# A change to a kernel

A Trainium2 kernel in raw Bass. Each change is traced through the code before it is run; then its result is given, and at the end why.

## The inputs

The reference program's inputs, by name, type and shape:

~~~text
x: float32 [6250, 256]
src: int32 [100000]
dst: int32 [100000]
L0_gnn_W: float32 [4, 64, 256]
L0_gnn_att: float32 [4, 128]
L0_mix_Wqkv: float32 [256, 768]
L0_mix_Wout: float32 [256, 256]
L0_mix_gamma: float32 [256]
L0_ffn_W_gat: float32 [256, 16]
L0_ffn_att_src: float32 [4, 4]
L0_ffn_att_dst: float32 [4, 4]
L0_ffn_b_gat: float32 [16]
L0_ffn_ln_gamma: float32 [16]
L0_ffn_ln_beta: float32 [16]
L0_ffn_W1: float32 [4, 256, 512]
L0_ffn_b1: float32 [4, 512]
L0_ffn_W2: float32 [4, 512, 256]
L0_ffn_b2: float32 [4, 256]
L0_ffn_edge_index: int32 [2, 131072]
~~~

## The kernel

This version passes the check below. Parts that the changes do not touch are left out, as marked.

~~~python
from contextlib import ExitStack
import concourse.bass as bass
from concourse import mybir
P = 128
N = 6250
NT = (N + P - 1) // P
NPAD = NT * P
LAST = N - (NT - 1) * P
D = 256
H = 4
EPS = 1e-5
NEG = -1.0e30
NOWHERE = 1 << 20
NS = NT + 1
MIX_HEADS, MIX_DIM = 8, 32
# ... lines 16 to 18 left out
V_ROW = 2 * (P + 1)
KV_EARLY = 39
# ... lines 21 to 37 left out
GNN = Graph("gnn", 100000, 784, 14, 256, 0.01, 28, 4, 4)
FFN = Graph("ffn", 131072, 1024, 16, 16, 0.2, 32, 2, 1)
# ... lines 40 to 63 left out
class Kernel:
# ... lines 65 to 69 left out
    def sb(self, stack, name, shape, dt=F32):
        return stack.enter_context(self.nc.sbuf_tensor(f"{self.part}_{name}", list(shape), dt))
    def several(self, stack, name, *shapes):
        sizes = [1] * len(shapes)
        for n, shape in enumerate(shapes):
            for d in shape[1:]:
                sizes[n] *= d
        whole, at, views = self.sb(stack, name, [P, sum(sizes)]), 0, []
        for shape, size in zip(shapes, sizes):
            view = whole[0:shape[0], at:at + size]
            if len(shape) == 3:
                view = view.rearrange("p (a b) -> p a b", b=shape[2])
            elif len(shape) == 4:
                view = view.rearrange("p (a b c) -> p a b c", b=shape[2], c=shape[3])
            views.append(view)
            at += size
        return views
    def ps(self, stack, name, shape, dt=F32):
        return stack.enter_context(self.nc.psum_tensor(f"{self.part}_{name}", list(shape), dt))
    def sem(self, stack, name):
        sem = self.nc.alloc_semaphore(f"{self.part}_{name}")
        if stack not in self.sems:
            self.sems[stack] = []
            stack.callback(self.clear_sems, stack)
        self.sems[stack].append(sem)
        return sem
# ... lines 96 to 98 left out
    def dram(self, name, shape, dt=F32):
        t = self.nc.dram_tensor(name, list(shape), dt, kind="Internal").ap()
        self.scratch[name] = t
        return t
    def setup(self):
# ... lines 104 to 109 left out
        self.tile_at = self.sb(keep, "tile_at", [P, NS])
        self.node_at = self.sb(keep, "node_at", [P, NS])
        self.ones_half = self.sb(keep, "ones_half", [P, 1], BF16)
        self.start_rows = {g.name: self.sb(keep, f"start_rows_{g.name}", [P, NT + 1, 1 + H]) for g in (GNN, FFN)}
        self.ed = {name: rows[:, 0:NT, 1:1 + H] for name, rows in self.start_rows.items()}
        self.seg_at = {g.name: self.sb(keep, f"seg_at_{g.name}", [P, NT + 1], I32) for g in (GNN, FFN)}
        self.end_at = {g.name: self.sb(keep, f"end_at_{g.name}", [P, NT], I32) for g in (GNN, FFN)}
        self.mend_at = {g.name: self.sb(keep, f"mend_at_{g.name}", [P, 1], I32) for g in (GNN, FFN)}
        self.whole_neg = {g.name: self.sb(keep, f"whole_neg_{g.name}", [P, 1]) for g in (GNN, FFN)}
        self.row_first = {g.name: self.sb(keep, f"row_first_{g.name}", [P, 1]) for g in (GNN, FFN)}
# ... lines 120 to 126 stand in the diff
        self.seg_dram = {g.name: self.dram(f"seg_{g.name}", [P * g.width, 1 + H]) for g in (GNN, FFN)}
        self.state_dram = {g.name: self.dram(f"state_{g.name}", [P * g.width + 1, g.state]) for g in (GNN, FFN)}
        ident, ones, lane, tile_at, node_at = self.ident, self.ones, self.lane, self.tile_at, self.node_at
        with ExitStack() as here:
            lane_i = self.sb(here, "lane_i", [P, P], I32)
            tile_i, node_i = self.sb(here, "tile_i", [P, NS], I32), self.sb(here, "node_i", [P, NS], I32)
            counted = self.sem(here, "counted")
            block = here.enter_context(nc.Block())
            @block.gpsimd
            def _(pool):
                pool.iota(lane_i[:, :], pattern=[[1, P]], base=0, channel_multiplier=0)
                pool.iota(tile_i[:, :], pattern=[[P, NS]], base=0, channel_multiplier=0)
                pool.iota(node_i[:, :], pattern=[[P, NS]], base=0, channel_multiplier=1).then_inc(counted, 1)
# ... lines 140 to 160 left out
    def search_few(self, g, stack):
        return self.sb(stack, f"few_{g.name}", [P, NS, g.width // g.sample])
    def search_parts(self, g, stack):
        S, B = g.width // g.sample, g.sample
# ... lines 165 to 170 left out
        (first_made, rows_counted, at_row_ready, samples_in, at_block_ready, blocks_in, base_ready, shifted,
         taken, places_ready) = (self.sem(stack, f"{name}_{n}") for n in names)
        class Steps:
            placed, next_taken = places_ready, taken
            def dve_first(dve, later):
                dve.tensor_scalar(bound[:, :], self.tile_at[:, :], -1.0, self.row_first[g.name][:, 0:1], ALU.mult, ALU.add)
                dve.drain()
                dve.tensor_tensor(later[:, :, :], self.lane[:, :].unsqueeze(1).to_broadcast([P, NS, P]),
                                  bound[:, :].unsqueeze(2).to_broadcast([P, NS, P]), ALU.is_gt).then_inc(first_made, 1)
            def pe_first(pe, later, out):
                pe.wait_ge(first_made, 1)
# ... lines 182 to 187 stand in the diff
                dve.drain()
                dve.tensor_copy(at_row[:, :], row[:, :]).then_inc(at_row_ready, 1)
            def pool_samples(pool, few):
                bound = pool.to_reg(P - 1)
                pool.wait_ge(at_row_ready, 1)
                for t in range(NS):
                    pool.indirect_dma_start(out=few[:, t, :], out_offset=None, in_=self.sample_dram[g.name][:, :],
                                            in_offset=bass.IndirectOffsetOnAxis(ap=at_row[:, t:t + 1], axis=0),
                                            bounds_check=bound, oob_is_err=False).then_inc(samples_in, 16)
            def dve_blocks(dve, few):
                dve.wait_ge(samples_in, 16 * NS)
# ... lines 199 to 214 left out
            def dve_base(dve, few):
                dve.wait_ge(blocks_in, 16 * NS)
# ... lines 217 to 221 left out
            def pe_next(pe, out):
                pe.wait_ge(base_ready, 1)
                pe.matmul(out[:, 0:NT], self.next_node[:, :], base[:, 0:NT], start=True, stop=False)
                pe.matmul(out[:, 0:NT], self.next_tile[:, :], base[:, 1:NS], start=False, stop=True).then_inc(shifted, 1)
            def dve_places(dve, following):
                dve.drain()
                dve.wait_ge(shifted, 1)
# ... lines 229 to 246 left out
    def kv_parts(self, stack):
        v_row = self.sb(stack, "v_row", [P, 2, V_ROW])
        names = ("v_ones", "kv_made", "kv_taken", "pad_set")
        v_ones, kv_made, kv_taken, pad_set = (self.sem(stack, n) for n in names)
        v_out = [self.sem(stack, f"v_out{s}") for s in range(2)]
        xt, wqkv, K = self.xt_all, self.wqkv, self.X
        def columns(s):
            return v_row[:, s, :].rearrange("p (j c) -> p j c", j=2)
        class Steps:
            def dve_ones(dve):
                for s in range(2):
                    ins = dve.memset(columns(s)[:, :, P:P + 1], 1.0)
                ins.then_inc(v_ones, 1)
            def dve_pad(dve):
# ... lines 261 to 266 stand in the diff
                if t >= 2:
                    pe.wait_ge(kv_taken, t - 1)
                for k in range(2):
                    mm = pe.matmul(out[:, t % 2, :], xt[:, t, k, :], wqkv[:, k, D:3 * D], start=(k == 0), stop=(k == 1))
                mm.then_inc(kv_made, 1)
            def act_kv(act, t, made):
# ... lines 273 to 276 left out
                if t >= 2:
                    act.wait_ge(v_out[t % 2], 16 * (t // 2))
# ... lines 279 to 281 left out
                act.activation(K[0:rows, t, :], made[0:rows, t % 2, 0:D], ACT.Copy).then_inc(kv_taken, 1)
            def sp_v(sp, t):
                sp.wait_ge(kv_taken, t + 1)
                sp.dma_start(self.v_dram[t * P:(t + 1) * P, :], v_row[:, t % 2, :]).then_inc(v_out[t % 2], 16)
            def sp_end(sp):
                for s in range(2):
                    sp.wait_ge(v_out[s], 16 * ((NT + 1 - s) // 2))
        return Steps
    def sort_parts(self, stack):
        io = self.io
        W, HALF = FFN.width, FFN.width // 2
# ... lines 293 to 298 left out
        few = self.sb(stack, "few_keys", [P, W // FFN.sample])
        tp = self.ps(stack, "sort_tp", [P, 2, HALF])
        placed, loaded, ready, turned, back, sorted_ready, tables_out = \
            (self.sem(stack, f"sort_{n}") for n in ("placed", "loaded", "ready", "turned", "back", "sorted_ready", "tables_out"))
# ... lines 303 to 314 left out
        at, _ = turned_buffers()
        class Steps:
# ... lines 317 to 333 left out
            def dve_stages(dve):
# ... lines 335 to 386 left out
                for k in range(ROW_BITS + 1, top + 1):
# ... lines 388 to 396 left out
                    for bit in bits_here:
                        if bit == bits_here[0] or bit == 0:
                            for h in range(2):
                                if bit == bits_here[0]:
                                    dve.wait_ge(back, (n - 1) * 2 + h + 1)
                                ins = compare(now, half(h), 1 << bit)
                                if bit == 0:
                                    ins.then_inc(ready, 1)
# ... lines 405 to 439 left out
            def sp_tables(sp):
# ... lines 441 to 443 left out
                sp.dma_start(self.sample_dram["ffn"][:, :], few[:, :]).then_inc(tables_out, 16)
                sp.wait_ge(tables_out, 32)
        return Steps
    def project(self, kv, kv_done, parts):
        nc, io = self.nc, self.io
        ident = self.ident
        X, xt = self.X, self.xt_all
        full = GNN.edges // GNN.width
        LOADS = NT // 7
        with ExitStack() as here:
            dst_i, edges = self.sb(here, "dst_i", [P, GNN.width], I32), self.sb(here, "sorted_dst", [P, GNN.width])
            few = self.sb(here, "few_dst", [P, GNN.width // GNN.sample])
            later = self.sb(here, "later", [P, NS, P], BF16)
# ... lines 457 to 473 left out
            find, found_few = self.search_parts(GNN, here), self.search_few(GNN, here)
            tp, pz = self.ps(here, "tp", [P, 2, 512]), self.ps(here, "pz", [P, 2, 512])
            pkv = self.ps(here, "pkv", [P, 2, 512])
# ... lines 477 to 506 left out
            def _(sp):
# ... lines 508 to 512 left out
                def load_x(g):
                    a, tiles = g * 7, (7 if g < LOADS - 1 else 6)
# ... lines 515 to 591 left out
            def _(pe):
# ... lines 593 to 618 left out
                for what, n in plan():
# ... lines 620 to 623 left out
                    elif what == "kv":
                        if n == 0:
                            pe.wait_ge(find.next_taken, 1)
# ... lines 627 to 632 left out
            def _(act):
# ... lines 634 to 641 left out
                def copy_turned(t):
                    act.wait_ge(turned, t + 1)
                    act.activation(xt[:, t, :, :].rearrange("p k n -> p (k n)"), tp[:, t % 2, 0:D], ACT.Copy).then_inc(xt_ready, 1)
                def copy_z(t):
                    act.wait_ge(projected, t + 1)
# ... lines 647 to 652 left out
                for k in range(2):
                    act.activation(wz[:, k, 0:D], pz[:, k, 0:D], ACT.Copy)
                    ins = act.activation(wz[:, k, D:D + 2 * H], tp[:, k, 0:2 * H], ACT.Copy)
                ins.then_inc(w_ready, 1)
# ... lines 657 to 674 left out
            def _(dve):
# ... lines 676 to 691 left out
                dve.tensor_copy(few[:, :], edges[:, :].rearrange("p (s b) -> p s b", b=GNN.sample)[:, :, 0]).then_inc(dst_ready, 1)
# ... lines 693 to 723 left out
                for k in stages:
                    if k == ROW_BITS + 2 and next(stages) == k:
# ... lines 726 to 729 left out
                        for u in range(GNN.slots):
                            dve.tensor_copy(parts.idx[:, u, :], self.edge_src["gnn"][:, u * GNN.chunk:(u + 1) * GNN.chunk]) \
                               .then_inc(parts.idx_ready, 1)
# ... lines 733 to 743 left out
    def starts_parts(self, g, mine, pa, pb):
        W = g.width
# ... lines 746 to 748 left out
        (seg, same, last, chain, carry_in, lastt, ramp, row_at, until, joined, whole, diag, whole_row) = self.several(
            mine, "start_parts",
            [P, W, 1 + H],
            [P, W],
            [P, H],
            [H, P + 1],
# ... lines 755 to 766 left out
        seg_loaded, last_ready, spread, chained, turned, ramps, carry_taken = (self.sem(mine, n) for n in names)
        class Steps:
# ... lines 769 to 775 left out
            def sp_end(sp):
                sp.wait_ge(seg_loaded, 16)
            def dve_all(dve):
                dve.wait_ge(ramps, 1)
                dve.tensor_copy(ramp[:, :], ramp_i)
                dve.tensor_copy(row_at[:, :], row_i[:, :])
                dve.wait_ge(seg_loaded, 16)
                dve.tensor_scalar(neg[:, :], seg[:, :, 0], NEG, None, ALU.mult)
                dve.tensor_scalar(same[:, :], seg[:, :, 0], -1.0, 1.0, ALU.mult, ALU.add)
                dve.tensor_reduce(whole[:, :], seg[:, :, 0], AX, ALU.max)
                dve.drain()
                dve.tensor_scalar(whole[:, :], whole[:, :], -1.0, 1.0, ALU.mult, ALU.add)
                for h in range(H):
                    dve.tensor_tensor_scan(ed[:, h, :], same[:, :], seg[:, :, 1 + h], 0.0, ALU.mult, ALU.add)
                dve.drain()
                dve.tensor_copy(last[:, :], ed[:, :, W - 1])
                dve.tensor_scalar(whole_neg[:, :], whole[:, :], -NEG, NEG, ALU.mult, ALU.add)
                dve.tensor_scalar(diag[:, :], ident[:, :], whole[:, 0:1], None, ALU.mult)
                dve.drain()
                dve.sem_inc(last_ready, 1)
                dve.tensor_tensor(ramp[:, :], ramp[:, :], seg[:, :, 0], ALU.mult)
                dve.tensor_scalar(joined[:, :], seg[:, 0, 0:1], -1.0, 1.0, ALU.mult, ALU.add)
                dve.drain()
                dve.tensor_reduce(until[:, :], ramp[:, :], AX, ALU.min)
                dve.drain()
                dve.tensor_tensor(until[:, :], until[:, :], row_at[:, :], ALU.add)
                dve.drain()
                dve.tensor_scalar(until[:, :], until[:, :], -float(NOWHERE), None, ALU.add)
                dve.drain()
                dve.tensor_tensor(until[:, :], until[:, :], joined[:, :], ALU.mult)
                dve.drain()
                dve.tensor_scalar(self.mend_at[g.name][:, :], until[:, :], float(NOWHERE), None, ALU.add)
                dve.wait_ge(spread, 1)
                dve.tensor_copy(whole_row[:, :], pb[0:H, :])
                dve.tensor_copy(lastt[:, :], pa[0:H, :])
                dve.memset(chain[:, 0:1], 0.0)
                dve.drain()
                dve.tensor_tensor_scan(chain[:, 1:P + 1], whole_row[:, :], lastt[:, :], 0.0, ALU.mult, ALU.add).then_inc(chained, 1)
                dve.wait_ge(turned, 1)
                dve.tensor_copy(carry_in[:, :], pa[:, 0:H]).then_inc(carry_taken, 1)
                dve.drain()
                for h in range(H):
                    dve.tensor_tensor_scan(ed[:, h, :], same[:, :], seg[:, :, 1 + h], carry_in[:, h:h + 1], ALU.mult, ALU.add)
            def pe_last(pe):
                pe.wait_ge(last_ready, 1)
                pe.transpose(pa[0:H, :], last[:, :], ident[:, :])
                pe.matmul(pb[0:H, :], ones[:, 0:H], diag[:, :], start=True, stop=True).then_inc(spread, 1)
            def pe_chain(pe):
                pe.wait_ge(chained, 1)
                pe.transpose(pa[:, 0:H], chain[:, 0:P], ident[0:H, 0:H]).then_inc(turned, 1)
        return Steps
# ... lines 827 to 844 stand in the diff
                begun.pool_ramps(pool)
                find.pool_samples(pool, few)
# ... lines 847 to 870 stand in the diff
                mm.then_inc(k_turned, 1)
                pe.wait_ge(k_diag, 1)
# ... lines 873 to 878 stand in the diff
                    kv.act_kv(act, t, pkv)
                for g in range(groups):
                    act.wait_ge(shifted, g + 1)
                    part = K[:, g * 7:(g + 1) * 7, :]
                    act.activation(part, part, ACT.Exp).then_inc(k_exp, 1)
            @block.vector
# ... lines 885 to 892 stand in the diff
                    kv.dve_taken(dve, t)
                    dve.tensor_tensor(km[:, :], km[:, :], K[:, t, :], ALU.max)
                dve.drain()
                dve.sem_inc(km_ready, 1)
                dve.wait_ge(k_turned, 1)
                dve.tensor_reduce(kcol[:, :], tp[:, :, 0:P], AX, ALU.max)
                dve.drain()
                for k in range(2):
                    ins = dve.tensor_scalar(kdiag[:, k, :], ident[:, :], kcol[:, k:k + 1], None, ALU.mult)
                ins.then_inc(k_diag, 1)
                dve.wait_ge(k_spread, 1)
                dve.tensor_copy(kmax[:, :], spread[:, 0, 0:D])
                dve.drain()
# ... lines 906 to 912 stand in the diff
            idx = self.sb(stack, "idx", [P, g.slots, g.chunk], I32)
            idx_ready, gather_begun = self.sem(sems, "idx_ready"), self.sem(sems, "gather_begun")
            gathered = [self.sem(sems, f"gathered{s}") for s in range(g.slots)]
        return Parts
    def first_gathers(self, pool, parts, bound, c):
        pool.wait_ge(parts.idx_ready, c + 1)
        pool.sem_inc(parts.gather_begun, 1)
        for t in range(GNN.chunk):
            pool.indirect_dma_start(
                out=parts.got[:, c, t, :], out_offset=None, in_=self.row_dram["gnn"][:, :],
                in_offset=bass.IndirectOffsetOnAxis(ap=parts.idx[:, c, t:t + 1], axis=0),
                bounds_check=bound, oob_is_err=False).then_inc(parts.gathered[c], 16)
    def chunk_parts(self, g, stack, fin, finm, parts):
        W, T, C, R, S, K = g.width, g.chunk, g.cols, g.row, g.state, g.per_head
        Q, KQ, SLOTS = g.passes, g.per_head // g.passes, g.slots
# ... lines 928 to 930 left out
        (e, m, dl, pm) = self.several(
            stack, "chunk_parts",
            [P, H, T],
            [P, 2, H, T + 1],
            [P, H, T + 1],
            [P, H, T])
# ... lines 937 to 947 left out
        logits_ready, w_ready, r_ready, weighed, scanned, carried, m_taken, rows_ready = (self.sem(stack, n) for n in names)
        idx_ready, gather_begun, gathered = parts.idx_ready, parts.gather_begun, parts.gathered
        last_weighed = self.sem(stack, "last_weighed")
        stored = [self.sem(stack, f"stored{s}") for s in range(2)]
# ... lines 952 to 956 left out
        class Steps:
            def pool_gather(pool, bound, c, i, u):
                pool.wait_ge(idx_ready, c + 1)
                if not first(i):
                    pool.wait_ge(weighed, c - (SLOTS - 1))
                    if g is GNN:
                        pool.wait_ge(last_weighed, c - (SLOTS - 1))
# ... lines 964 to 998 left out
            def act_exps(act, c, u):
                s = u % 2
                act.wait_ge(logits_ready, c + 1)
                act.activation(w[:, :, :], pm[:, :, :], ACT.Exp).then_inc(w_ready, 1)
# ... lines 1003 to 1008 left out
                act.activation(idx[:, u, :], src[:, bass.ds((c + SLOTS) * T, T)], ACT.Copy).then_inc(idx_ready, 1)
            def dve_weigh(dve, c, u):
# ... lines 1011 to 1014 left out
                for h in range(H - 1 if g is GNN else H):
                    mine = got[:, u, :, h * K:(h + 1) * K]
                    ins = dve.tensor_tensor(of_head(h, s).rearrange("p q k t -> p t q k"), mine.rearrange("p t (q k) -> p t q k", q=Q),
                                            w[:, h, :].unsqueeze(2).unsqueeze(3).to_broadcast([P, T, Q, KQ]), ALU.mult)
                ins.then_inc(weighed, 1)
                dve.drain()
            def act_weigh(act, c, u):
                s, h = u % 2, H - 1
                act.wait_ge(r_ready, c + 1)
                for t in range(T):
                    ins = act.activation(of_head(h, s)[:, :, :, t], got[:, u, t, h * K:(h + 1) * K].rearrange("p (q k) -> p q k", q=Q),
                                         ACT.Copy, scale=y[:, s, C + h, t + 1:t + 2])
                ins.then_inc(last_weighed, 1)
            def dve_scan(dve, c, s):
# ... lines 1029 to 1033 left out
                for q in range(Q):
                    a, b = q * RC, (q + 1) * RC + (H if q == Q - 1 else 0)
                    some = y[:, s, a:b, :].rearrange("p c t -> p (c t)")
                    ins = dve.tensor_tensor_scan(some, r[s][:, 0:b - a, :].rearrange("p c t -> p (c t)"), some, 0.0, ALU.mult, ALU.add)
                ins.then_inc(scanned, 1)
# ... lines 1039 to 1042 left out
            def act_rows(act, c, i, s):
# ... lines 1044 to 1053 left out
                for q in range(Q):
                    of_pass = y[:, s, q * RC:(q + 1) * RC, 1:T + 1].rearrange("p (h k) t -> p h k t", h=H)
                    ins = act.activation(out[:, q, :, :, :], of_pass, ACT.Copy)
                ins.then_inc(rows_ready, 1)
# ... lines 1058 to 1060 left out
            def sp_end(sp):
                for s in range(2):
                    sp.wait_ge(stored[s], 16 * (g.chunks // 2))
# ... lines 1064 to 1068 left out
    def carry(self, g, fin, finm, nodes=None):
        nc = self.nc
        C, S, K = g.cols, g.state, g.per_head
        ident, ones, whole_neg, state_dram = self.ident, self.ones, self.whole_neg[g.name], self.state_dram[g.name]
        with ExitStack() as mine:
            groups = [(a, min(a + P, C)) for a in range(0, C, P)] + [(C, C + H)]
# ... lines 1075 to 1088 left out
            ends, parts = self.several(mine, "mend_parts", [P, S], [P, 2, H])
            mend_at = self.mend_at[g.name]
            pa, pb, pc = (self.ps(mine, n, [P, 512]) for n in ("pa", "pb", "pc"))
            names = ("sel_made", "diag_ready", "spread", "max_ready", "f_ready", "f_turned", "fin_ready", "fin_turned", "run_ready",
                     "run_turned", "ends_clear", "ends_in", "parts_ready", "parts_exp", "mended", "ends_out")
            (sel_made, diag_ready, spread, max_ready, f_ready, f_turned, fin_ready, fin_turned, run_ready, run_turned,
             ends_clear, ends_in, parts_ready, parts_exp, mended, ends_out) = (self.sem(mine, n) for n in names)
# ... lines 1096 to 1118 left out
            def _(pe):
# ... lines 1120 to 1125 left out
                pe.transpose(pc[:, H:2 * H], f1[:, :], ident[0:H, 0:H]).then_inc(f_turned, 1)
# ... lines 1127 to 1133 left out
                pe.wait_ge(run_ready, len(groups))
# ... lines 1135 to 1142 left out
            def _(dve):
# ... lines 1144 to 1173 left out
                dve.tensor_tensor(fin[:, C:C + H], fin[:, C:C + H], f1c[:, :], ALU.mult).then_inc(fin_ready, 1)
# ... lines 1175 to 1186 left out
                for n, state in enumerate((ends, table)):
                    by_head = state[:, 0:C].rearrange("p (h k) -> p h k", k=K)
                    dve.tensor_tensor(by_head, by_head, heads(parts[:, n, :], K), ALU.mult)
                    dve.tensor_tensor(state[:, C:C + H], state[:, C:C + H], parts[:, n, :], ALU.mult)
                dve.drain()
                dve.tensor_tensor(ends[:, 0:C + H], ends[:, 0:C + H], table[:, 0:C + H], ALU.add).then_inc(mended, 1)
            @block.scalar
            def _(act):
                act.wait_ge(max_ready, 1)
                act.activation(f0[:, :], f0[:, :], ACT.Exp)
# ... lines 1197 to 1222 stand in the diff
                [P, 2, D + 6],
# ... lines 1224 to 1235 stand in the diff
            def in_quads(eng, head, tail, step):
                for c in range(head * 4):
                    step(c, c // 4, c % 4, c // 2)
                with eng.Fori(head, tail) as b:
                    for u in range(4):
                        step(b * 4 + u, b, u, b * 2 + u // 2)
                for c in range(tail * 4, quads * 4):
                    step(c, c // 4, c % 4, c // 2)
            def has(c, lag, last=NT - 1):
                return not isinstance(c, int) or 0 <= c - lag <= last
            def by_head(ap):
                return ap.rearrange("p (h d) -> p h d", d=MIX_DIM)
            def each(ap):
                return ap.unsqueeze(2).to_broadcast([P, MIX_HEADS, MIX_DIM])
# ... lines 1250 to 1252 left out
            def _(pool):
                bound = pool.to_reg(NPAD - 1)
                def step(c, b, u, i):
                    if not (isinstance(c, int) and c < GATHERED_EARLY):
                        edge.pool_gather(pool, bound, c, b, u)
                in_quads(pool, 1, quads, step)
            @block.sync
# ... lines 1260 to 1279 stand in the diff
                            sp.wait_ge(projected, c - 5)
                        t = c - 2
                        sp.dma_start(xt[:, (u + 2) % 4, :], self.xt_dram[bass.ds(t, 1), :, :].rearrange("a p f -> p (a f)")) \
                          .then_inc(xt_in[(u + 2) % 4], 16)
                    if has(c, LAG):
                        sp.wait_ge(measured, c - LAG + 1)
                        sp.dma_start(self.mix_dram[rows_of(c - LAG), :], out[:, 1 - s, :]).then_inc(mix_out[1 - s], 16)
                in_quads(sp, 3, 12, step)
                edge.sp_end(sp)
                sp.wait_ge(w_in, 32)
                for s in range(2):
# ... lines 1291 to 1306 stand in the diff
                pe.wait_ge(ctxt_ready, 1)
                pe.wait_ge(w_in, 32)
                for j in range(2):
                    mm = pe.matmul(pm[:, j * D:(j + 1) * D], ctxt[:, j, :], wout[:, j, :], start=True, stop=True)
                mm.then_inc(cw_made, 1)
                def project_q(t, slot, loads):
                    pe.wait_ge(xt_in[slot], loads)
                    if not first(t):
                        pe.wait_ge(q_shifted, t)
                    for k in range(2):
                        mm = pe.matmul(pq[:, 0:D], xt[:, slot, k * P:(k + 1) * P], wq[:, k, :], start=(k == 0), stop=(k == 1))
                    mm.then_inc(projected, 1)
                def tile(t, slot, loads, more):
# ... lines 1320 to 1322 left out
                    if first(t):
                        pe.wait_ge(cw_ready, 1)
# ... lines 1325 to 1341 left out
            def _(act):
                def copy_turned(t):
# ... lines 1344 to 1346 left out
                    act.activation(qt[:, :], pm[:, 0:D], ACT.Copy).then_inc(qt_ready, 1)
                def copy_out(t, s, i):
# ... lines 1349 to 1351 left out
                    act.activation(out[:, s, 0:D], pm[:, D:2 * D], ACT.Copy).then_inc(out_ready, 1)
                def step(c, b, u, i):
# ... lines 1354 to 1357 left out
                    if has(c, LAG):
                        t = c - LAG
                        act.wait_ge(q_shifted, t + 1)
                        act.activation(q[:, 1 - s, :], q[:, 1 - s, :], ACT.Exp).then_inc(q_exp, 1)
# ... lines 1362 to 1365 left out
                    if has(c, LAG + 1):
                        copy_out(c - LAG - 1, s, i - 4)
                    if isinstance(c, int) and c == LAG - 1:
                        act.wait_ge(ctx_turned, 1)
                        act.activation(ctxt[:, :, :].rearrange("p j c -> p (j c)"), pq[:, 0:D], ACT.Copy).then_inc(ctxt_ready, 1)
                        act.wait_ge(cw_made, 1)
                        act.activation(cw[:, :, :].rearrange("p j c -> p (j c)"), pm[:, :], ACT.Copy).then_inc(cw_ready, 1)
                in_quads(act, 3, quads, step)
                copy_turned(NT - 1)
                edge.act_rows(act, GNN.chunks - 1, GNN.chunks // 2 - 1, 1)
# ... lines 1376 to 1395 stand in the diff
                    dve.drain()
                    if not (isinstance(t, int) and t < 2):
                        dve.wait_ge(q_turned, t - 1)
                    dve.tensor_tensor(by_head(q[:, s, :]), by_head(pq[:, 0:D]), each(mx[:, :]), ALU.subtract).then_inc(q_shifted, 1)
                def normalise_q(t, s):
                    dve.wait_ge(q_exp, t + 1)
                    dve.tensor_reduce(sm[:, :], by_head(q[:, s, :]), AX, ALU.add)
                    dve.drain()
                    dve.reciprocal(sm[:, :], sm[:, :])
                    dve.drain()
                    dve.tensor_tensor(by_head(q[:, s, :]), by_head(q[:, s, :]), each(sm[:, :]), ALU.mult).then_inc(q_ready, 1)
# ... lines 1407 to 1411 left out
                def step(c, b, u, i):
                    s = u % 2
                    edge.dve_logits(dve, c, b, u)
                    if has(c, LAG):
                        shift_q(c - LAG, 1 - s)
                    if not first(c):
                        edge.dve_scan(dve, c - 1, 1 - s)
                    edge.dve_weigh(dve, c, u)
                    if has(c, LAG):
# ... lines 1421 to 1428 stand in the diff
                measure(NT - 2, 1, (NT - 2) // 2)
                measure(NT - 1, 0, (NT - 1) // 2)
    def node_loads(self, stack):
        io, G, X = self.io, 7, self.X
        groups = NT // G
        mix = self.sb(stack, "mix", [P, 2, G, D + 6])
        cleared = self.sem(stack, "cleared")
        x_in = [self.sem(stack, f"x_in{q}") for q in range(groups)]
        rows_in = [self.sem(stack, f"rows_in{s}") for s in range(2)]
        class Steps:
# ... lines 1439 to 1443 left out
            def sp_first(sp):
                for q in range(groups):
                    a, tiles = q * G, (G if q < groups - 1 else G - 1)
# ... lines 1447 to 1451 left out
                sp.dma_start(X[0:LAST, NT - 1, :], io["x"][(NT - 1) * P:N, :]).then_inc(x_in[groups - 1], 16)
# ... lines 1453 to 1455 left out
    def nodes_gnn(self, mean, rstd, find, nodes):
        nc, io = self.nc, self.io
        g = GNN
        C, S, K = g.cols, g.state, g.per_head
        G = 7
        groups = NT // G
        X = self.X
        with ExitStack() as here:
            st = self.sb(here, "st", [P, 2, G, S])
            mix, x_in, rows_in = nodes.rows, nodes.x_ready, nodes.rows_ready
            few = self.search_few(FFN, here)
# ... lines 1467 to 1480 left out
            gamma_in, taken, eps_set, measured, root_made, scale_ready, levelled, mix_used, vars_ready, root_again = \
                (self.sem(here, n) for n in names)
            got = [self.sem(here, f"got{s}") for s in range(2)]
# ... lines 1484 to 1505 left out
            def _(act):
# ... lines 1507 to 1512 left out
                for q in range(groups):
# ... lines 1514 to 1516 left out
                    for u in range(G):
                        t = q * G + u
                        ins = act.activation(mix[:, s, u, 0:D], mix[:, s, u, 0:D], ACT.Identity, bias=shift[:, t:t + 1], scale=scale[:, t:t + 1])
                    ins.then_inc(levelled, 1)
# ... lines 1521 to 1525 left out
            def _(dve):
# ... lines 1527 to 1546 left out
                for q in range(groups):
# ... lines 1548 to 1553 left out
                    dve.tensor_tensor(by_head(ya[:, :, :]), by_head(st[:, s, :, 0:C]),
                                      den[:, :, :].unsqueeze(3).to_broadcast([P, G, H, K]), ALU.mult).then_inc(taken, 1)
# ... lines 1556 to 1561 left out
                    dve.wait_ge(x_in[q], 16 if q < groups - 1 else 32)
# ... lines 1563 to 1579 left out
    def ffn_and_experts(self, fin, finm, xt_all):
# ... lines 1581 to 1588 left out
        with ExitStack() as here:
# ... lines 1590 to 1596 left out
            w_loaded, hid_made, hid_ready, out_made, out_used = (self.sem(here, n) for n in names)
            y_out = self.sem(here, "y_out")
            edge = self.chunk_parts(FFN, here, fin, finm, self.gather_parts(FFN, here, here))
            begun = self.starts_parts(FFN, here, po[:, 3, 0:P], po[:, 3, P:2 * P])
# ... lines 1601 to 1734 left out
    def finish(self, own_h, own_m, out):
        nc, io = self.nc, self.io
        g = FFN
        C, S, K = g.cols, g.state, g.per_head
        G = FFN_BLOCK
        groups = NT // G
        PARTS = ((0, 3), (3, groups))
        with ExitStack() as here:
# ... lines 1743 to 1772 left out
            def tiles(part):
# ... lines 1774 to 1809 left out
            def _(dve):
# ... lines 1811 to 1826 left out
                def merge(q):
                    at = slice(q * G, (q + 1) * G)
                    theirs, mine = d[:, q % 2, 0, :, :], d[:, q % 2, 1, :, :]
# ... lines 1830 to 1887 left out
                def combine(b):
                    s = b % Y_SLOTS
                    dve.wait_ge(self.fin_y_in[s], 16 * (b // Y_SLOTS) + 16)
                    for e in range(EXPERTS):
                        for t in range(G):
                            ins = dve.scalar_tensor_tensor(x[:, b * G + t, :], yv[:, s, t, e, :], gate[:, b * G + t, e:e + 1],
# ... lines 1894 to 1896 left out
                    ins.then_inc(ready, 1)
# ... lines 1898 to 1911 left out
    def project_ffn(self, own, own_m, xt_all, mean, rstd):
# ... lines 1913 to 1915 left out
        with ExitStack() as here:
# ... lines 1917 to 1923 left out
            (att_clear, w_loaded, w_turned, wt_ready, w_made, w_ready, xn_ready, turned, xt_ready, projected, evac, starts_out, x_stored, stored) = \
                (self.sem(here, n) for n in names)
# ... lines 1926 to 1929 left out
            def _(sp):
# ... lines 1931 to 1938 left out
                for q in range(NT // 7):
                    a = q * 7
                    sp.wait_ge(evac, a + 7)
                    sp.dma_start(self.row_dram["ffn"][a * P:(a + 7) * P, :].rearrange("(t p) c -> p t c", p=P),
                                 own[:, a:a + 7, 0:FFN.row]).then_inc(stored, 16)
# ... lines 1944 to 1946 left out
            def _(pool):
                self.scatter_starts(FFN, pool, starts_out, lambda t: pool.wait_ge(evac, t + 1))
            @block.tensor
            def _(pe):
# ... lines 1951 to 1966 left out
                def products(t):
# ... lines 1968 to 1972 left out
                    mm.then_inc(projected, 1)
# ... lines 1974 to 1979 left out
            def _(act):
                act.wait_ge(w_turned, 1)
                for k in range(2):
                    ins = act.activation(wt[:, k, :], tp[0:C, k, 0:P], ACT.Copy)
                ins.then_inc(wt_ready, 1)
                act.wait_ge(w_made, 1)
                for k in range(2):
                    ins = act.activation(w[:, k, C:C + 2 * H], pw[:, k * 2 * H:(k + 1) * 2 * H], ACT.Copy)
                ins.then_inc(w_ready, 1)
# ... lines 1989 to 1991 left out
                def copy_products(t):
                    act.wait_ge(projected, t + 1)
# ... lines 1994 to 2014 left out
    def run(self, out):
        def begin(part):
            self.part = part
        with self.keep:
# ... lines 2019 to 2021 left out
            with ExitStack() as later:
                mean, rstd = self.several(later, "rows_norm", [P, NT], [P, NT])
                fin, finm = self.several(later, "last_states", [P, GNN.cols + H], [P, H])
                begin("search")
                find = self.search_parts(FFN, later)
                with ExitStack() as mine:
                    begin("edges")
                    self.edge_src["gnn"] = self.sb(mine, "src_gnn", [P, GNN.width + GNN.slots * GNN.chunk], I32)
                    self.edge_tiles(GNN, mine)
                    parts = self.gather_parts(GNN, mine, later)
# ... lines 2032 to 2037 stand in the diff
                        kv = self.kv_parts(with_k)
# ... lines 2039 to 2047 stand in the diff
                with ExitStack() as with_xt:
                    xt_all = self.sb(with_xt, "xt_all", [P, 2, NPAD])
                    with ExitStack() as with_x:
                        begin("x_again")
                        self.X = self.sb(with_x, "X", [P, NT, D])
                        nodes = self.node_loads(with_x)
                        begin("carry_gnn")
                        self.carry(GNN, fin, finm, nodes)
                        begin("nodes_gnn")
                        self.nodes_gnn(mean, rstd, find, nodes)
                        begin("project_ffn")
                        self.project_ffn(own, own_m, xt_all, mean, rstd)
                    with ExitStack() as mine:
                        begin("edges_ffn")
                        self.edge_tiles(FFN, mine)
                        last, last_m = fin[:, 0:FFN.cols + H], finm
# ... lines 2064 to 2090 left out
~~~

## The check

Each version is built for the chip and then run in the instruction-level simulator with its race detector on. The run must end, and the outputs must be finite and agree with the reference within bounds. A version can fail by a data race, a semaphore race, a deadlock, NaN or inf, wrong values, a read of memory that it has not written, or a refusal by the build. The simulator fills memory that was never written with NaN and refuses most reads of bytes that still belong to an earlier tile.

## Change 1, to the kernel above

~~~diff
--- before.py
+++ after.py
@@ -120,7 +120,7 @@
         self.edge_src = {"ffn": self.sb(keep, "src_ffn", [P, FFN.width + FFN.slots * FFN.chunk], I32)}
         self.row_dram = {"gnn": self.dram("gnn_rows", [NPAD, GNN.row]), "ffn": self.dram("ffn_rows", [NPAD, FFN.row])}
         self.xt_dram = self.dram("xt", [NT, P, 2 * P])
-        self.e_dram, self.v_dram = self.dram("k_exps", [NPAD, D]), self.dram("v_rows", [NPAD, V_ROW])
+        self.v_dram = self.dram("v_rows", [NPAD, V_ROW])
         self.mix_dram = self.dram("mix_rows", [NPAD, D + 6])
         self.block_dram = {g.name: self.dram(f"blocks_{g.name}", [P * g.width // g.sample, g.sample]) for g in (GNN, FFN)}
         self.sample_dram = {g.name: self.dram(f"samples_{g.name}", [P, g.width // g.sample]) for g in (GNN, FFN)}
@@ -182,6 +182,8 @@
                 for t in range(NS):
                     mm = pe.matmul(out[:, t:t + 1], later[:, t, :], self.ones_half[:, :], start=True, stop=True)
                 mm.then_inc(rows_counted, 1)
+            def sp_counted(sp):
+                sp.wait_ge(rows_counted, 1)
             def dve_rows(dve, counts):
                 dve.wait_ge(rows_counted, 1)
                 dve.tensor_scalar(row[:, :], counts[:, 0:NS], -1.0, 0.0, ALU.add, ALU.max)
@@ -261,6 +263,11 @@
                 dve.memset(K[P - 32:P, NT - 1, :], NEG).then_inc(pad_set, 1)
             def pool_done(pool, t):
                 pool.wait_ge(kv_made, t + 1)
+            def pe_all_taken(pe):
+                pe.wait_ge(kv_taken, NT)
+            def sp_stored(sp, tiles):
+                for s in range(2):
+                    sp.wait_ge(v_out[s], 16 * ((tiles + 1 - s) // 2))
             def dve_taken(dve, t):
                 dve.wait_ge(kv_taken, t + 1)
             def pe_kv(pe, t, out):
@@ -827,18 +834,24 @@
     def edge_tiles(self, g, stack):
         self.neg = self.sb(stack, "neg", [P, g.width])
         self.ed_edge = self.sb(stack, "ed_edge", [P, H, g.width])
-    def key_exps(self, kv, kv_done, stack, find):
+    def key_context(self, kv, kv_done, stack, find, context):
         nc = self.nc
         ident, ones, K = self.ident, self.ones, self.X
-        groups = NT // 7
+        groups, GT, SLOTS = NT // 7, 4, 2
+        loads = (NT + GT - 1) // GT
         with ExitStack() as mine:
-            few, later = self.search_few(FFN, mine), self.sb(mine, "later", [P, NS, P], BF16)
+            few = self.search_few(FFN, mine)
+            with ExitStack() as counting:
+                later = self.sb(counting, "later", [P, NS, P], BF16)
+            v_in = self.sb(mine, "v_in", [P, NS * P // 2])[:, 0:SLOTS * GT * V_ROW]                 .rearrange("p (s t c) -> p s t c", s=SLOTS, t=GT)
             pa, pb = self.ps(mine, "pa", [P, P]), self.ps(mine, "pb", [P, P])
             begun = self.starts_parts(GNN, mine, pa, pb)
-            (km, kdiag, kmax, kcol) = self.several(mine, "kmax_parts", [P, D], [P, 2, P], [P, D], [P, 2])
+            (km, kdiag, kmax, kcol, bmask, rden) = self.several(
+                mine, "kmax_parts", [P, D], [P, 2, P], [P, D], [P, 2], [P, P], [P, 2])
             pkv, tp, spread = (self.ps(mine, n, [P, 2, 512]) for n in ("pkv", "tp", "spread"))
-            names = ("km_ready", "k_turned", "k_diag", "k_spread", "shifted", "k_exp", "e_out")
-            km_ready, k_turned, k_diag, k_spread, shifted, k_exp, e_out = (self.sem(mine, n) for n in names)
+            names = ("km_ready", "k_turned", "k_diag", "k_spread", "shifted", "k_exp", "summed")
+            km_ready, k_turned, k_diag, k_spread, shifted, k_exp, summed = (self.sem(mine, n) for n in names)
+            v_back = [self.sem(mine, f"v_back{s}") for s in range(SLOTS)]
             block = mine.enter_context(nc.Block())
             @block.gpsimd
             def _(pool):
@@ -847,24 +860,26 @@
             @block.sync
             def _(sp):
                 begun.sp_load(sp)
+                def load_v(g):
+                    n = min(GT, NT - g * GT)
+                    kv.sp_stored(sp, g * GT + n)
+                    if g >= SLOTS:
+                        sp.wait_ge(summed, g - SLOTS + 1)
+                    sp.dma_start(v_in[:, g % SLOTS, 0:n, :],
+                                 self.v_dram[g * GT * P:(g * GT + n) * P, :].rearrange("(t p) d -> p t d", p=P)).then_inc(v_back[g % SLOTS], 16)
                 for t in range(kv_done, NT):
                     kv.sp_v(sp, t)
-                for g in range(groups):
-                    sp.wait_ge(k_exp, g + 1)
-                    sp.dma_start(self.e_dram[g * 7 * P:(g + 1) * 7 * P, :].rearrange("(t p) d -> p t d", p=P),
-                                 K[:, g * 7:(g + 1) * 7, :]).then_inc(e_out, 16)
-                kv.sp_end(sp)
+                find.sp_counted(sp)
+                for g in range(loads):
+                    load_v(g)
                 begun.sp_end(sp)
-                sp.wait_ge(e_out, 16 * groups)
             @block.tensor
             def _(pe):
+                for t in range(kv_done, kv_done + 3):
+                    kv.pe_kv(pe, t, pkv)
                 find.pe_first(pe, later, spread[:, 1, :])
-                for t in range(kv_done, NT):
+                for t in range(kv_done + 3, NT):
                     kv.pe_kv(pe, t, pkv)
-                    if t == kv_done + 5:
-                        begun.pe_last(pe)
-                    elif t == kv_done + 7:
-                        begun.pe_chain(pe)
                 pe.wait_ge(km_ready, 1)
                 for k in range(2):
                     mm = pe.transpose(tp[:, k, 0:P], km[:, k * P:(k + 1) * P], ident[:, :])
@@ -873,6 +888,21 @@
                 for k in range(2):
                     mm = pe.matmul(spread[:, 0, k * P:(k + 1) * P], ones[:, :], kdiag[:, k, :], start=True, stop=True)
                 mm.then_inc(k_spread, 1)
+                kv.pe_all_taken(pe)
+                for g in range(loads):
+                    pe.wait_ge(v_back[g % SLOTS], 16 * (g // SLOTS + 1))
+                    for t in range(g * GT, min(g * GT + GT, NT)):
+                        if t % 7 == 0:
+                            pe.wait_ge(k_exp, t // 7 + 1)
+                        for j in range(2):
+                            mm = pe.matmul(pkv[:, j, 0:P + 1], K[:, t, j * P:(j + 1) * P],
+                                           v_in[:, g % SLOTS, t % GT, j * (P + 1):(j + 1) * (P + 1)],
+                                           start=(t == 0), stop=(t == NT - 1))
+                    mm.then_inc(summed, 1)
+                    if g == 6:
+                        begun.pe_last(pe)
+                    elif g == 8:
+                        begun.pe_chain(pe)
             @block.scalar
             def _(act):
                 for t in range(kv_done, NT):
@@ -885,8 +915,12 @@
             def _(dve):
                 kv.dve_pad(dve)
                 find.dve_first(dve, later)
+                dve.memset(bmask[:, :], 0.0)
+                dve.drain()
+                for a in range(P // MIX_DIM):
+                    b = slice(a * MIX_DIM, (a + 1) * MIX_DIM)
+                    dve.memset(bmask[b, b], MIX_DIM ** -0.5)
                 find.dve_rows(dve, spread[:, 1, :])
-                begun.dve_all(dve)
                 dve.tensor_reduce(km[:, :], K[:, 0:kv_done, :].rearrange("p t c -> p c t"), AX, ALU.max)
                 for t in range(kv_done, NT):
                     dve.drain()
@@ -906,7 +940,14 @@
                 for g in range(groups):
                     part = K[:, g * 7:(g + 1) * 7, :]
                     dve.tensor_tensor(part, part, kmax[:, :].unsqueeze(1).to_broadcast([P, 7, D]), ALU.subtract).then_inc(shifted, 1)
+                begun.dve_all(dve)
                 find.dve_blocks(dve, few)
+                dve.wait_ge(summed, loads)
+                for j in range(2):
+                    dve.reciprocal(rden[:, j:j + 1], pkv[:, j, P:P + 1])
+                dve.drain()
+                for j in range(2):
+                    dve.scalar_tensor_tensor(context[:, j, :], pkv[:, j, 0:P], rden[:, j:j + 1], bmask[:, :], ALU.mult, ALU.mult)
     def gather_parts(self, g, stack, sems):
         class Parts:
             got = self.sb(stack, "got", [P, g.slots, g.chunk, g.row])
@@ -1197,26 +1238,20 @@
                 act.activation(f1[:, :], f1[:, :], ACT.Exp).then_inc(f_ready, 1)
                 act.wait_ge(parts_ready, 1)
                 act.activation(parts[:, :, :], parts[:, :, :], ACT.Exp).then_inc(parts_exp, 1)
-    def gnn_edges(self, fin, finm, parts):
+    def gnn_edges(self, fin, finm, parts, ctx):
         nc, io = self.nc, self.io
         ident = self.ident
-        LAG, SLOTS, GT = 7, 2, 4
-        groups = (NT + GT - 1) // GT
-        SCALE = MIX_DIM ** -0.5
+        LAG = 7
         quads = GNN.chunks // 4
         assert quads * 4 == GNN.chunks and LAG + NT == GNN.chunks
         with ExitStack() as here:
             edge = self.chunk_parts(GNN, here, fin, finm, parts)
-            e_in, v_in = self.sb(here, "e_in", [P, SLOTS, GT, D]), self.sb(here, "v_in", [P, SLOTS, GT, V_ROW])
-            (wq, wout, cw, bmask, ctx, ctxt, rden, xt, q, qt, out, mx, sm) = self.several(
+            (wq, wout, cw, ctxt, xt, q, qt, out, mx, sm) = self.several(
                 here, "mix_parts",
                 [P, 2, D],
                 [P, 2, D],
                 [P, 2, D],
-                [P, P],
                 [P, 2, P],
-                [P, 2, P],
-                [P, 2],
                 [P, 4, D],
                 [P, 2, D],
                 [P, D],
@@ -1224,12 +1259,10 @@
                 [P, MIX_HEADS],
                 [P, MIX_HEADS])
             pq, pm = self.ps(here, "pq", [P, 512]), self.ps(here, "pm", [P, 512])
-            pc = [pq, pm]
-            names = ("w_in", "summed", "ctx_ready", "ctx_turned", "ctxt_ready", "cw_made", "cw_ready", "projected", "q_shifted", "q_exp",
+            names = ("w_in", "ctx_turned", "ctxt_ready", "cw_made", "cw_ready", "projected", "q_shifted", "q_exp",
                      "q_ready", "q_turned", "qt_ready", "mixed", "out_ready", "measured")
-            (w_in, summed, ctx_ready, ctx_turned, ctxt_ready, cw_made, cw_ready, projected, q_shifted, q_exp,
+            (w_in, ctx_turned, ctxt_ready, cw_made, cw_ready, projected, q_shifted, q_exp,
              q_ready, q_turned, qt_ready, mixed, out_ready, measured) = (self.sem(here, n) for n in names)
-            ev_in = [self.sem(here, f"ev_in{s}") for s in range(SLOTS)]
             xt_in = [self.sem(here, f"xt_in{u}") for u in range(4)]
             mix_out = [self.sem(here, f"mix_out{s}") for s in range(2)]
             block = here.enter_context(nc.Block())
@@ -1260,20 +1293,8 @@
             def _(sp):
                 sp.dma_start(wq[:, :, :], io["L0_mix_Wqkv"][:, 0:D].rearrange("(k p) c -> p k c", p=P)).then_inc(w_in, 16)
                 sp.dma_start(wout[:, :, :], io["L0_mix_Wout"].rearrange("(k p) c -> p k c", p=P)).then_inc(w_in, 16)
-                def load_ev(g):
-                    if g >= SLOTS:
-                        sp.wait_ge(summed, g - SLOTS + 1)
-                    n = min(GT, NT - g * GT)
-                    at = slice(g * GT * P, (g * GT + n) * P)
-                    sp.dma_start(e_in[:, g % SLOTS, 0:n, :], self.e_dram[at, :].rearrange("(t p) d -> p t d", p=P)).then_inc(ev_in[g % SLOTS], 16)
-                    sp.dma_start(v_in[:, g % SLOTS, 0:n, :], self.v_dram[at, :].rearrange("(t p) d -> p t d", p=P)).then_inc(ev_in[g % SLOTS], 16)
-                for g in range(8):
-                    load_ev(g)
                 def step(c, b, u, i):
                     s = u % 2
-                    if isinstance(c, int) and c == 1:
-                        for g in range(8, groups):
-                            load_ev(g)
                     edge.sp_store(sp, c, s)
                     if has(c, 2):
                         if has(c, 6):
@@ -1291,16 +1312,6 @@
                     sp.wait_ge(mix_out[s], 16 * ((NT + 1 - s) // 2))
             @block.tensor
             def _(pe):
-                for g in range(groups):
-                    s = g % SLOTS
-                    pe.wait_ge(ev_in[s], 32 * (g // SLOTS + 1))
-                    last = min(GT, NT - g * GT) - 1
-                    for u in range(last + 1):
-                        for j in range(2):
-                            mm = pe.matmul(pc[j][:, 0:P + 1], e_in[:, s, u, j * P:(j + 1) * P], v_in[:, s, u, j * (P + 1):(j + 1) * (P + 1)],
-                                           start=(g == 0 and u == 0), stop=(g == groups - 1 and u == last))
-                    mm.then_inc(summed, 1)
-                pe.wait_ge(ctx_ready, 1)
                 for j in range(2):
                     mm = pe.transpose(pq[:, j * P:(j + 1) * P], ctx[:, j, :], ident[:, :])
                 mm.then_inc(ctx_turned, 1)
@@ -1376,20 +1387,7 @@
                 copy_out(NT - 1, 0, GNN.chunks // 2 - 4)
             @block.vector
             def _(dve):
-                dve.memset(bmask[:, :], 0.0)
-                dve.drain()
-                for a in range(P // MIX_DIM):
-                    b = slice(a * MIX_DIM, (a + 1) * MIX_DIM)
-                    dve.memset(bmask[b, b], SCALE)
                 edge.dve_start(dve)
-                def context():
-                    dve.wait_ge(summed, groups)
-                    for j in range(2):
-                        dve.reciprocal(rden[:, j:j + 1], pc[j][:, P:P + 1])
-                    dve.drain()
-                    for j in range(2):
-                        ins = dve.scalar_tensor_tensor(ctx[:, j, :], pc[j][:, 0:P], rden[:, j:j + 1], bmask[:, :], ALU.mult, ALU.mult)
-                    ins.then_inc(ctx_ready, 1)
                 def shift_q(t, s):
                     dve.wait_ge(projected, t + 1)
                     dve.tensor_reduce(mx[:, :], by_head(pq[:, 0:D]), AX, ALU.max)
@@ -1421,8 +1419,6 @@
                         normalise_q(c - LAG, 1 - s)
                     if has(c, LAG + 2):
                         measure(c - LAG - 2, 1 - s, i - 5 if s == 0 else i - 4)
-                    if isinstance(c, int) and c == LAG - 1:
-                        context()
                 in_quads(dve, 3, quads, step)
                 edge.dve_scan(dve, GNN.chunks - 1, 1)
                 edge.dve_end(dve)
@@ -2032,6 +2028,7 @@
                     shared = parts.got[:, :, :, :].rearrange("p u t r -> p (u t r)")
                     self.xt_all = shared[:, 0:NT * D].rearrange("p (t k n) -> p t k n", k=2, n=P)
                     self.wqkv = shared[:, NT * D:NT * D + 6 * D].rearrange("p (k c) -> p k c", k=2)
+                    context = self.sb(mine, "context", [P, 2, P])
                     with ExitStack() as with_k:
                         begin("rows")
                         self.X = self.sb(with_k, "X", [P, NT, D])
@@ -2039,9 +2036,9 @@
                         begin("project")
                         self.project(kv, KV_EARLY, parts)
                         begin("keys")
-                        self.key_exps(kv, KV_EARLY, mine, find)
+                        self.key_context(kv, KV_EARLY, mine, find, context)
                     begin("stage1")
-                    self.gnn_edges(fin, finm, parts)
+                    self.gnn_edges(fin, finm, parts, context)
                 own, own_m = self.several(later, "by_node", [P, NT, FFN.cols + 2 * H], [P, NT, H])
                 own_h = own[:, :, 0:FFN.cols]
                 begin("ffn")
~~~

### Trace

1. The diff, hunk by hunk.
 - `e_dram` is removed; `v_dram` stays.
 - `search_parts` gains `sp_counted`, a second waiter on `rows_counted`.
 - `kv_parts` gains `pe_all_taken` (`kv_taken` ≥ NT) and `sp_stored` (`v_out[s]`).
 - `key_exps` becomes `key_context`. `later` goes into a closed stack `counting`; `v_in` is allocated next; `bmask`, `rden`, `summed` and `v_back[2]` are new.
 - SP: the e stores go; 13 v loads come.
 - PE: three kv tiles precede `pe_first`; the K^T V accumulation runs in `pkv`; `pe_last` and `pe_chain` move to g = 6 and 8.
 - DVE: `bmask` memsets are added, `dve_all` moves behind the shifts, and the context is computed at the end.
 - `gnn_edges` loses e/v loads, PE accumulation, `context()` and their semaphores; `ctx` is a parameter.
 - `run` allocates `context` [P, 2, P] in `mine`.

2. Overlay of `v_in` on `later`. NS = 50, so `later` is 50·128·2 = 12800 bytes per partition, and `v_in` is 3200 fp32 = 12800 bytes, of which 2·4·258 = 2064 elements are viewed. `counting` is closed before `v_in` is allocated, so the two may share bytes. Can a load land while PE still reads `later`? PE reads it only in `pe_first`, whose last matmul carries `mm.then_inc(rows_counted, 1)`. The Trainium skill's tensor page states that matmuls start and end in program order, so that increment covers all 50. SP runs `find.sp_counted(sp)` before `load_v(0)`. DVE wrote `later` before `first_made`, which PE waited for. The order is complete even though the handle outlives its stack; a builder objection to using the handle so late is not visible in the printed lines.

3. Start of PE. Tiles 39, 40, 41 run before `pe_first`. `pe_kv(39)` waits `kv_taken` ≥ 38, met in the earlier block; tile 40 waits 39, likewise met; tile 41 waits 40, which needs ACT's tile 39. ACT's tile 39 waits `v_out[1]` ≥ 16·19 = 304, the nineteen odd tiles 1 to 37, already issued. No dependence on `pe_first` appears. Then `pe_first` waits `first_made`, which DVE gives after `dve_pad` and `dve_first`, as in the old order. SP puts `sp_counted` after all `sp_v` calls; PE reaches `pe_first` without needing SP beyond that. No cycle.

4. SP loads. `sp_stored(sp, 4)` waits 16·(5//2) = 32 and 16·(4//2) = 32. For g = 6, tiles = 28: 16·14 on both. For g = 12, n = 1, tiles = 49: 16·25 = 400 and 16·24 = 384, the same totals as the removed `kv.sp_end`. Can partial completions of two stores meet a wait early, as the DMA page warns? ACT may write tile t's `v_row` slot only after `v_out[t % 2]` ≥ 16·(t//2), and SP stores t only after `kv_taken` ≥ t+1. Hence at most one store per slot is in flight, and a threshold names a definite prefix. Every DRAM read is behind its stores.

5. `v_back`. Slot g%2 gets one DMA per load; PE waits 16·(g//2+1): 16 for g = 0 and 1, 32 for 2, 64 for 6, 112 for 12. Load g waits `summed` ≥ g−1, that is, PE has finished load g−2 in that slot. That PE work itself waited for the earlier DMA. One in flight per semaphore; PE consumes all 13 completions. The last load writes only t = 0, and PE reads only `48 % 4` = 0 there, so no stale part is used.

6. K operands. `t % 7 == 0` waits `k_exp` ≥ 1, 2, …, 7 at t = 0, 7, …, 42. ACT's exponent of group g covers K tiles 7g to 7g+6 and increments at its end. Each matmul is thus covered. The stationary is 128 columns and the moving 129 fp32 columns; the output of 129 fp32 fits one bank. Pad rows of K hold NEG and become zero after exp, as with the old e path, since V's full 128 rows were used then too.

7. Reuse of `pkv`. Could ACT still be reading kv results? `pe_all_taken` waits `kv_taken` ≥ 49, placed on ACT's last read of each tile. Then `start=(t == 0)` clears bits per bank. j = 0 and j = 1 are 512 fp32 apart, so lie in two 2 KiB banks, and neither start clears the other. The intervening `pe_last` and `pe_chain` write `pa` and `pb`, separate tensors. `pkv` needs whole banks since kv outputs fill 512 columns, and `tp` and `spread` cover others; `pa` and `pb` therefore do not sit in the two filled banks. `start=(t==0)`/`stop=(t==48)` make one group per bank.

8. Moved `dve_all`: deadlock? DVE issues all seven shifts first, so ACT can finish `k_exp` without PE's sum. DVE then signals `last_ready` and waits `spread`. PE reaches g = 6 with `k_exp` = 4 and loads 0 to 6, which depend on `summed` 5 at most; `pe_last` then signals. DVE makes `chained`; PE passes g = 7 and 8 and signals `turned`. SP needs only `summed` during this. DVE's next wait on `summed` 13 comes after `dve_blocks`, whose `samples_in` comes from pool after `at_row_ready`, given before the shifts. No cycle. `pa` is rewritten by `pe_chain` only after `chained`, behind DVE's copy of `pa`; another bank is in use by PE meanwhile.

9. Context. DVE waits `summed` ≥ 13, then `reciprocal`, drain, `scalar_tensor_tensor`. One PSUM tensor input, `bmask` and the scalar in SBUF: legal under the PSUM page's one-input rule. `bmask`: zero memset, drain, four blocks at partitions 0, 32, 64, 96; many later drains precede its use. PE has no further write to `pkv`. Values are the old formula.

10. Crossing into `gnn_edges`. `ctx_ready` is gone, so PE's transpose reads `context` with the end of the previous block between. Is that an order? `mend_at`, written by DVE in `dve_all` and used by the later carry, has no semaphore of its own in the printed lines, so block ends likely synchronise; the exact implementation is not printed. `context` lives in `mine`, outside `with_k`, so its bytes stay owned.

11. Rest of `gnn_edges`. PE transposes into `pq`, waits `ctxt_ready`; ACT copies at c = 6, then waits `cw_made`. ACT steps 0 to 6 need DVE logits only; DVE first needs `projected` at c = 7. PE reaches `project_q` after ACT frees `pq`. SP's xt loads for c = 2 to 5 need no projection. The removed names `pc`, `bmask`, `e_in` have no printed uses left.

12. Space. The keys block grows by 512 + 8 + 1024 bytes per partition; the total cannot be formed. The edges block shrinks by over 16 KiB.

13. Weighing: no fault survives. The riskiest access is the DMA into `v_in` over `later`; `find.sp_counted(sp)` closes it, with PE's in-order completion. The remaining doubts are the unseen space total and the handle used after its stack closes. The forecast is a pass.

Verdict before the run: it passes the check (chance of passing: 82 in 100).

### Result

The version passed the check. It also gave the right result on a Trainium2 chip.

## Why change 1 passed

A near version failed with a data race:

~~~text
RaceCondition: Single-core race (core 0)
WRITE(keys_later) without proper synchronization with prior op WRITE(keys_start_parts) that updates keys_seg_loaded to 16, but this WRITE only waited on keys_seg_loaded >= 0 since its last clear or decrement (1 increments before that are not counted). The prior op is SDMA packets on HWDGE queue of SP (qSPDynamicHW) engines 0,1,2,3,4,5,6,7,8,9,10,11,12,13,14,15 (#135 on engine 0).
[cut]
~~~

From that version to this one:

~~~diff
--- before.py
+++ after.py
@@ -844,5 +844,5 @@
             with ExitStack() as counting:
                 later = self.sb(counting, "later", [P, NS, P], BF16)
-            v_in = self.sb(mine, "v_in", [P, SLOTS, GT, V_ROW])
+            v_in = self.sb(mine, "v_in", [P, NS * P // 2])[:, 0:SLOTS * GT * V_ROW]                 .rearrange("p (s t c) -> p s t c", s=SLOTS, t=GT)
             pa, pb = self.ps(mine, "pa", [P, P]), self.ps(mine, "pb", [P, P])
             begun = self.starts_parts(GNN, mine, pa, pb)
~~~

`later` takes 50·128·2 = 12800 bytes per partition, and its stack closes before the next allocation. So the next buffers allocated may reuse its bytes while `find.dve_first(dve, later)` still writes them.

Two buffers matter. The loads into `v_in` are safe: `find.sp_counted(sp)` comes before them, and `rows_counted` follows the last PE read of `later`. The weaker place is `start_parts`, allocated after `v_in`. Its `seg` view comes first, and `begun.sp_load(sp)` opens the SP queue with no wait before it.

The line that keeps this right is `[P, NS * P // 2]`: 3200 fp32, exactly 12800 bytes. `v_in` thus covers all of `later`, and `start_parts` begins beyond it.

The near version gave `v_in` only its used 2·4·258 = 2064 fp32, or 8256 bytes. That left 4544 bytes of `later` for `start_parts`. The message names this pair: a write of `keys_later` against the DMA write of `keys_start_parts` that raises `keys_seg_loaded`, with nothing waited for. The differing line is the allocation size alone.

Before the change, `later` lived in `mine` beside `start_parts`, so they shared no bytes. The rule comes from the message and the code: a write must be ordered behind an earlier DMA into the same bytes.

The trace in hindsight. The forecast was right, but its reason covers only half the risk. Step 2 computed the deciding equality, 12800 against 12800, and closed the `v_in` loads correctly; it never asked what `start_parts` could overlap.

Step 13 is false in "The riskiest access is the DMA into `v_in` over `later`": the near run shows it is `begun.sp_load(sp)` into `start_parts`, which `find.sp_counted(sp)` does not order. The padded size closes it.

Step 10 guessed at block ends. Step 11's "need DVE logits only" rested on left-out lines of ACT's step, and it is too narrow: `act_rows` also waits for DVE's `scanned` and SP's `stored`. The pass settles step 2's late handle and step 12's unformed space total, and it fits the guess in step 10. The other counts hold on recount.

To carry over. When a change closes a buffer's stack while the buffer is still in use and lays another over it, compare both sizes in bytes, and check every buffer allocated next for an early DMA that no wait orders behind that use.
